# A change to a kernel

A Trainium2 kernel in raw Bass for eight cores. Each change is traced through the code before it is run; then its result is given, and at the end why.

## The inputs

From the reference program:

~~~python
kernel_name = 'mk_prb_d1_jaxref_1024_2b498a'
def setup_inputs(seed: int = 0):
    np.random.seed(seed)
    _w = jnp.asarray
    def _L0_attn_setup():
        import jax, jax.numpy as jnp
        import numpy as np
        B, S, D_IN, D_OUT = (4, 2048, 1024, 1024)
        key = jax.random.key(seed)
        ks = jax.random.split(key, 7)
        return {'X': jax.random.normal(ks[0], (B, S, D_IN), dtype=jnp.float32), 'Wq': jax.random.normal(ks[1], (D_IN, D_OUT), dtype=jnp.float32) * (1.0 / np.sqrt(D_IN)), 'bq': jax.random.normal(ks[2], (D_OUT,), dtype=jnp.float32) * 0.02, 'Wk': jax.random.normal(ks[3], (D_IN, D_OUT), dtype=jnp.float32) * (1.0 / np.sqrt(D_IN)), 'bk': jax.random.normal(ks[4], (D_OUT,), dtype=jnp.float32) * 0.02, 'Wv': jax.random.normal(ks[5], (D_IN, D_OUT), dtype=jnp.float32) * (1.0 / np.sqrt(D_IN)), 'bv': jax.random.normal(ks[6], (D_OUT,), dtype=jnp.float32) * 0.02}
    _L0_attn_in = _L0_attn_setup()
    def _L0_ffn_setup():
        import jax, jax.numpy as jnp
        import numpy as np
        EMB = 1024
        FF = 4 * EMB
        def _ternary(w):
            scale = jnp.maximum(jnp.mean(jnp.abs(w)), 1e-08)
            w_t = jnp.clip(jnp.round(w / scale), -1.0, 1.0)
            return w + jax.lax.stop_gradient(w_t - w)
        key = jax.random.key(seed)
        kx, k1, k2, kb1, kb2 = jax.random.split(key, 5)
        x = jax.random.normal(kx, (4, 2048, EMB), dtype=jnp.float32)
        lim1 = 1.0 / np.sqrt(EMB)
        lim2 = 1.0 / np.sqrt(FF)
        W1 = jax.random.uniform(k1, (FF, EMB), jnp.float32, -lim1, lim1)
        b1 = jax.random.uniform(kb1, (FF,), jnp.float32, -lim1, lim1)
        W2 = jax.random.uniform(k2, (EMB, FF), jnp.float32, -lim2, lim2)
        b2 = jax.random.uniform(kb2, (EMB,), jnp.float32, -lim2, lim2)
        return {'x': x, 'W1': W1, 'b1': b1, 'W2': W2, 'b2': b2}
    _L0_ffn_in = _L0_ffn_setup()
    _d = {
        "L0_attn_X": _L0_attn_in["X"],
        "L0_attn_Wq": _L0_attn_in["Wq"],
        "L0_attn_bq": _L0_attn_in["bq"],
        "L0_attn_Wk": _L0_attn_in["Wk"],
        "L0_attn_bk": _L0_attn_in["bk"],
        "L0_attn_Wv": _L0_attn_in["Wv"],
        "L0_attn_bv": _L0_attn_in["bv"],
        "L0_ffn_W1": _L0_ffn_in["W1"],
        "L0_ffn_b1": _L0_ffn_in["b1"],
        "L0_ffn_W2": _L0_ffn_in["W2"],
        "L0_ffn_b2": _L0_ffn_in["b2"],
    }
    _x0 = _d["L0_attn_X"]
    _d["L0_attn_X"] = jax.random.normal(jax.random.fold_in(jax.random.key(seed), 1), (16, 4096, 1024), dtype=_x0.dtype)
    del _x0
    return _d
~~~

## The kernel

This version passes the check below. Lines that stand in the diff are not repeated here, as marked.

~~~python
import numpy as np
import ml_dtypes
from contextlib import ExitStack
import concourse.bass as bass
import concourse.mybir as mybir
from concourse.bass_utils import run_bass_kernel_spmd
F32 = mybir.dt.float32
BF16 = mybir.dt.bfloat16
FP8 = mybir.dt.float8e4
AF = mybir.ActivationFunctionType
ALU = mybir.AluOpType
AX = mybir.AxisListType
D = 1024
FF = 4096
NJ = 8
NFT = 32
INV = 1.0 / 32.0
G = 8
NZ = 10
class Steps:
    def __init__(self, eng, sem):
        self.eng = eng
        self.sem = sem
        self.n = 0
    def mark(self, ins):
        ins.then_inc(self.sem, 1)
        self.n += 1
    def settle(self):
        self.eng.wait_ge(self.sem, self.n)
def build_program(nc, B, SEQ):
    NG = B * G
    NT = 4 * NG
    ROWS = B * SEQ
    assert SEQ == G * 512 and B == 2
    x_h = nc.dram_tensor("x", [ROWS, D], F32, kind="ExternalInput")
    wqt_h = nc.dram_tensor("wqt", [D, D], F32, kind="ExternalInput")
    wkt_h = nc.dram_tensor("wkt", [D, D], F32, kind="ExternalInput")
    wv_h = nc.dram_tensor("wv", [D, D], F32, kind="ExternalInput")
    w1t_h = nc.dram_tensor("w1t", [D, FF], F32, kind="ExternalInput")
    w2t_h = nc.dram_tensor("w2t", [FF, D], F32, kind="ExternalInput")
    bq_h = nc.dram_tensor("bq_l", [128, 8], F32, kind="ExternalInput")
    bk_h = nc.dram_tensor("bk_l", [128, 8], F32, kind="ExternalInput")
    b1_h = nc.dram_tensor("b1_l", [128, 32], F32, kind="ExternalInput")
    bv_h = nc.dram_tensor("bv_r", [1, D], F32, kind="ExternalInput")
    b2_h = nc.dram_tensor("b2_r", [1, D], F32, kind="ExternalInput")
    id_h = nc.dram_tensor("ident", [128, 128], BF16, kind="ExternalInput")
    tril_h = nc.dram_tensor("trilw", [128, 512], BF16, kind="ExternalInput")
    nmi_h = nc.dram_tensor("nm_init", [128, 32 * NZ], F32, kind="ExternalInput")
    zi_h = nc.dram_tensor("z_init", [128, 32 * NZ], F32, kind="ExternalInput")
    out_h = nc.dram_tensor("out", [ROWS, D], F32, kind="ExternalOutput")
    xs_h = nc.dram_tensor("xs", [G * 128, 4096], BF16, kind="Internal")
    ctx = ExitStack()
    def sb(name, shape, dt):
        return ctx.enter_context(nc.sbuf_tensor(name, shape, dt))
    def sem(name):
        return ctx.enter_context(nc.semaphore(name))
    xnt = sb("xnt", [128, G * 4096], BF16)
    w1s = sb("w1s", [128, NJ * FF], FP8)
    w2s = sb("w2s", [128, NFT * D], FP8)
    r1 = sb("r1", [128, 16384], BF16)
    r2 = sb("r2", [128, 9216], F32)
    r3 = sb("r3", [128, 2048], F32)
    b1l = sb("b1l", [128, 32], F32)
    bql = sb("bql", [128, 8], F32)
    bkl = sb("bkl", [128, 8], F32)
    bqb = sb("bqb", [128, 8], BF16)
    csb = sb("csb", [128, 8], F32)
    kap = sb("kap", [128, 1], F32)
    ident = sb("ident_sb", [128, 128], BF16)
    bst = sb("bst", [128, 4 * 12], F32)
    mv = sb("mv", [128, 4 * 2], F32)
    vpe = sb("vpe", [128, 4], F32)
    lnv = sb("lnv", [128, 4], F32)
    rstd = sb("rstd", [128, 4], F32)
    dd = sb("dd", [128, NT], F32)
    rr = sb("rr", [128, NT], F32)
    mrow = sb("mrow", [128, 32], F32)
    zrow = sb("zrow", [128, 32], F32)
    rz = sb("rz", [128, 32], F32)
    thr = sb("thr", [128, 4], F32)
    acc = sb("acc", [128, 64], F32)
    csum = sb("csum", [128, 2], F32)
    ones = sb("ones_sb", [128, 128], F32)
# ... lines 84 to 89 stand in the diff
    xld = r2[:, 0:4096]
    xnb = r2[:, 4096:6144].bitcast(BF16)
    stg = r2[:, 6144:9216]
    xo = r2[:, 0:5120]
    wv = r2[:, 5120:9216].bitcast(BF16)
    wbk = r3[:, 0:1024]
    trilw = r3[:, 1024:1280].bitcast(BF16)
    nm = r3[:, 1280:1280 + 32 * NZ]
    zc = r3[:, 1600:1600 + 32 * NZ]
    bvb = r3[:, 0:1024]
    b2b = r3[:, 1024:2048]
    ps = ctx.enter_context(nc.psum_tensor("ps", [128, 8 * 512], F32))
    def bank(b, w=512):
        return ps[:, b * 512:b * 512 + w]
# ... lines 104 to 112 stand in the diff
    d_wv = sem("d_wv")
    d_bb = sem("d_bb")
    d_xr = [sem(f"d_xr{i}") for i in range(8)]
    d_xo = [sem(f"d_xo{i}") for i in range(5)]
    d_out = [sem(f"d_out{i}") for i in range(5)]
    pe_t = sem("pe_t")
    pe_b = sem("pe_b")
    pe_a = sem("pe_a")
    pe_c = sem("pe_c")
    pe_q = sem("pe_q")
    pe_s = sem("pe_s")
    pe_r = sem("pe_r")
    pe_h = sem("pe_h")
# ... lines 126 to 131 stand in the diff
    a_q = sem("a_q")
    a_e = sem("a_e")
    a_abs = sem("a_abs")
    a_f = sem("a_f")
    a_h = sem("a_h")
    v_own = sem("v_own")
    v_bk = sem("v_bk")
    v_var = sem("v_var")
# ... lines 140 to 146 stand in the diff
    v_thr = sem("v_thr")
    v_w = sem("v_w")
    v_m = sem("v_m")
# ... lines 150 to 165 stand in the diff
            return w1t_h.ap()[j * 128:(j + 1) * 128, q * 1024:(q + 1) * 1024]
        return w2t_h.ap()[(k - 32) * 128:(k - 31) * 128, :]
    def w_dst(k):
# ... lines 169 to 200 stand in the diff
            sp.dma_start(xo[:, (k % 5) * 1024:(k % 5 + 1) * 1024], x_rows(q)).then_inc(d_xo[k % 5], 16)
        for k in range(5):
            load_xo(k)
        sp.wait_ge(v_fin, 2)
        sp.dma_start(bvb, bv_h.ap().to_broadcast([128, D])).then_inc(d_bb, 16)
        sp.dma_start(b2b, b2_h.ap().to_broadcast([128, D])).then_inc(d_bb, 16)
        for k in range(NT):
            q = 4 * order[k // 4] + k % 4
            sp.wait_ge(v_o, 2 * k + 2)
            sp.dma_start(out_h.ap()[q * 128:(q + 1) * 128, :], xo[:, (k % 5) * 1024:(k % 5 + 1) * 1024]
                         ).then_inc(d_out[k % 5], 16)
            if k % 4 == 3 and k // 4 < G:
                m = k // 4
                sp.wait_ge(pe_o, 2 * k + 2)
                sp.wait_ge(d_xs, 16 * G)
                sp.dma_start(xnt[:, m * 4096:(m + 1) * 4096], xs_h.ap()[m * 128:(m + 1) * 128, :]).then_inc(d_xr[m], 16)
            if k + 5 < NT:
                sp.wait_ge(d_out[k % 5], 16 * (k // 5 + 1))
                load_xo(k + 5)
# ... lines 220 to 243 stand in the diff
        for k in range(NT):
            gp.wait_ge(d_xo[k % 5], 16 * (k // 5 + 1))
            xt = xo[:, (k % 5) * 1024:(k % 5 + 1) * 1024]
            gp.tensor_tensor(xt, xt, b2b, ALU.add).then_inc(p_add, 1)
    def vector_prog(v):
# ... lines 249 to 258 stand in the diff
            own.settle()
            v.tensor_scalar(vpe[:], mv[:].rearrange("p (i k) -> p i k", k=2)[:, :, 1], 1e-5, None, ALU.add
                            ).then_inc(v_var, 1)
        def norm(n):
            v.wait_ge(a_rs, n + 1)
# ... lines 264 to 284 stand in the diff
                v.wait_ge(pe_t, q + 1)
                v.tensor_copy(slot[:, :, i * 128:(i + 1) * 128],
                              bank16(4 + q % 2).rearrange("p (j c) -> p j c", j=NJ)).then_inc(v_xt, 1)
        def term(n, m):
            b, g = divmod(n, G)
            c, qp = divmod(m - tb(n), 4)
            tile = 4 * g + qp
            w = 512 if c < g else (qp + 1) * 128
            src = bank(m % 4, w)
# ... lines 294 to 333 stand in the diff
            own.settle()
            own.mark(v.tensor_reduce(mrow[:], nm3, axis=AX.X, op=ALU.min))
            own.settle()
            v.tensor_tensor(nm3, nm3, mrow[:].unsqueeze(2).to_broadcast([128, 32, NZ]), ALU.subtract).then_inc(v_m, 1)
            v.wait_ge(a_f, b + 1)
            own.mark(v.tensor_tensor(zc, zc, nm, ALU.mult))
            own.settle()
            own.mark(v.tensor_reduce(zrow[:], zc3, axis=AX.X, op=ALU.add))
            own.settle()
            own.mark(v.reciprocal(rz[:], zrow[:]))
# ... lines 344 to 407 stand in the diff
        def rcol(k):
            c = 4 * order[k // 4] + k % 4
            return rr[:, c:c + 1]
        def xtile(k):
            return xo[:, (k % 5) * 1024:(k % 5 + 1) * 1024]
        def bias(k):
            v.wait_ge(p_add, k + 1)
            own.mark(v.scalar_tensor_tensor(xtile(k), bvb, rcol(k), xtile(k), ALU.mult, ALU.add))
        bias(0)
        for k in range(NT):
            v.wait_ge(pe_v, k + 1)
            own.settle()
            v.scalar_tensor_tensor(xtile(k), ps[:, 6 * 512:8 * 512], rcol(k), xtile(k), ALU.mult, ALU.add
                                   ).then_inc(v_v, 1)
            if k + 1 < NT:
                bias(k + 1)
            v.wait_ge(v_v, k + 1)
            for h in range(2):
                v.wait_ge(pe_o, 2 * k + h + 1)
                xh = xtile(k)[:, h * 512:(h + 1) * 512]
                v.tensor_tensor(xh, bank(2 * (k % 2) + h), xh, ALU.add).then_inc(v_o, 1)
    def scalar_prog(a):
        own = Steps(a, a_own)
        def rstds(n):
            a.wait_ge(v_var, n + 1)
            if n >= 1:
                a.wait_ge(v_xn, 4 * n)
            own.mark(a.activation(lnv[:], vpe[:], AF.Ln))
            own.settle()
            a.activation(rstd[:], lnv[:], AF.Exp, scale=-0.5).then_inc(a_rs, 1)
        def term(n, m):
            b, g = divmod(n, G)
            c, qp = divmod(m - tb(n), 4)
            w = 512 if c < g else (qp + 1) * 128
            col = (4 * g + qp) * NZ + (c if c < g else G)
            a.wait_ge(v_mx, m + 1)
# ... lines 444 to 495 stand in the diff
                a.wait_ge(pe_h, m + 1)
                a.activation(ht[:, f * 512:(f + 1) * 512], bank(4 + f % 2), AF.Gelu, bias=b1l[:, f:f + 1]).then_inc(a_h, 1)
    def tensor_prog(t):
        def transposes(n):
            for i in range(4):
                q = 4 * n + i
                t.wait_ge(v_xn, q + 1)
                if q >= 2:
                    t.wait_ge(v_xt, q - 1)
                for j in range(NJ):
                    k = t.transpose(bank16(4 + q % 2)[:, j * 128:(j + 1) * 128],
                                    xnb[:, i * 1024 + j * 128:i * 1024 + (j + 1) * 128], ident[:])
                k.then_inc(pe_t, 1)
        def queries(n):
            slot = (n % G) * 4096
# ... lines 511 to 516 stand in the diff
                    k = t.matmul(bank(6 + m % 2), aw[:, j * 1024 + e * 128:j * 1024 + (e + 1) * 128],
                                 xnt[:, slot + j * 512:slot + (j + 1) * 512], start=j == 0, stop=j == NJ - 1)
                k.then_inc(pe_q, 1)
        def scores(n, c):
            g = n % G
            for qp in range(4):
                m = tb(n) + 4 * c + qp
                w = 512 if c < g else (qp + 1) * 128
                if m >= 4:
                    t.wait_ge(a_e, m - 3)
                for j in range(NJ):
                    o = (n % 2) * 4096 + j * 512 + qp * 128
# ... lines 529 to 600 stand in the diff
            n = order[i]
            slot = (n % G) * 4096
            if n < G:
                t.wait_ge(d_xr[n], 16)
            for f in range(NFT):
                m = i * NFT + f
                if m >= 2:
                    t.wait_ge(a_h, m - 1)
                for j in range(NJ):
                    k = t.matmul(bank(4 + f % 2), w1s[:, j * FF + f * 128:j * FF + (f + 1) * 128],
                                 xnt[:, slot + j * 512:slot + (j + 1) * 512], start=j == 0, stop=j == NJ - 1)
                k.then_inc(pe_h, 1)
            for r in range(4):
                q = 4 * i + r
                if q == 0:
                    t.wait_ge(d_wv, 16)
                    t.wait_ge(a_e, tb(NG - 1) + 4 * G)
                else:
                    t.wait_ge(v_v, q)
                for h in range(2):
                    for j in range(NJ):
                        k = t.matmul(bank(6 + h), xnt[:, slot + j * 512 + r * 128:slot + j * 512 + (r + 1) * 128],
                                     wv[:, j * 1024 + h * 512:j * 1024 + (h + 1) * 512], start=j == 0, stop=j == NJ - 1)
                k.then_inc(pe_v, 1)
                if r == 0:
                    t.wait_ge(a_h, (i + 1) * NFT)
                for h in range(2):
                    if q >= 2:
                        t.wait_ge(v_o, 2 * (q - 2) + h + 1)
                    for f in range(NFT):
                        k = t.matmul(bank(2 * (q % 2) + h), ht[:, f * 512 + r * 128:f * 512 + (r + 1) * 128],
                                     w2s[:, f * 1024 + h * 512:f * 1024 + (h + 1) * 512], start=f == 0, stop=f == NFT - 1)
                    k.then_inc(pe_o, 1)
    blk = ctx.enter_context(nc.Block())
    blk.sync(sync_prog)
    blk.gpsimd(pool_prog)
    blk.vector(vector_prog)
    blk.scalar(scalar_prog)
    blk.tensor(tensor_prog)
    ctx.close()
    return nc
def _host_inputs(L0_attn_Wq, L0_attn_bq, L0_attn_Wk, L0_attn_bk, L0_attn_Wv, L0_attn_bv,
                 L0_ffn_W1, L0_ffn_b1, L0_ffn_W2, L0_ffn_b2):
    f32 = lambda a: np.ascontiguousarray(np.asarray(a, dtype=np.float32))
    trilw = np.ones((128, 512), dtype=ml_dtypes.bfloat16)
    trilw[:, 384:] = np.tril(np.ones((128, 128), dtype=ml_dtypes.bfloat16))
    nm_init = np.full((128, 32, NZ), 1e30, dtype=np.float32)
    z_init = np.zeros((128, 32, NZ), dtype=np.float32)
    for t in range(31):
        nm_init[:, t, NZ - 1] = 0.0
        z_init[:, t, NZ - 1] = 4096 - 128 * (t + 1)
    common = {
        "wqt": f32(np.asarray(L0_attn_Wq).T), "wkt": f32(np.asarray(L0_attn_Wk).T), "wv": f32(L0_attn_Wv),
        "w1t": f32(np.asarray(L0_ffn_W1).T), "w2t": f32(np.asarray(L0_ffn_W2).T),
        "bq_l": f32(np.asarray(L0_attn_bq).reshape(8, 128).T),
        "bk_l": f32(np.asarray(L0_attn_bk).reshape(8, 128).T),
        "b1_l": f32(np.asarray(L0_ffn_b1).reshape(32, 128).T),
        "bv_r": f32(np.asarray(L0_attn_bv).reshape(1, D)),
        "b2_r": f32(np.asarray(L0_ffn_b2).reshape(1, D)),
        "ident": np.eye(128, dtype=ml_dtypes.bfloat16),
        "trilw": trilw,
        "nm_init": nm_init.reshape(128, 32 * NZ),
        "z_init": z_init.reshape(128, 32 * NZ),
    }
    return common
def kernel(L0_attn_X, L0_attn_Wq, L0_attn_bq, L0_attn_Wk, L0_attn_bk,
           L0_attn_Wv, L0_attn_bv, L0_ffn_W1, L0_ffn_b1, L0_ffn_W2, L0_ffn_b2):
    NB, SEQ, _ = L0_attn_X.shape
    ncores = 8
    bpc = NB // ncores
    X = np.ascontiguousarray(np.asarray(L0_attn_X, dtype=np.float32)).reshape(NB * SEQ, D)
    common = _host_inputs(L0_attn_Wq, L0_attn_bq, L0_attn_Wk, L0_attn_bk, L0_attn_Wv,
                          L0_attn_bv, L0_ffn_W1, L0_ffn_b1, L0_ffn_W2, L0_ffn_b2)
    nc = bass.Bass("TRN2", target_bir_lowering=False)
    build_program(nc, bpc, SEQ)
    in_maps = []
    for c in range(ncores):
        m = dict(common)
        m["x"] = np.ascontiguousarray(X[c * bpc * SEQ:(c + 1) * bpc * SEQ, :])
        in_maps.append(m)
    res = run_bass_kernel_spmd(nc, in_maps, core_ids=list(range(ncores)))
    out = np.concatenate([np.asarray(r["out"]) for r in res.results], axis=0)
    return out.reshape(NB, SEQ, D)
~~~

## The check

Each version is built for the chip and then run in the instruction-level simulator with its race detector on. The run must end, and the outputs must be finite and agree with the reference within bounds. A version can fail by a data race, a semaphore race, a deadlock, NaN or inf, wrong values, a read of memory that it has not written, or a refusal by the build. The simulator fills memory that was never written with NaN and refuses most reads of bytes that still belong to an earlier tile.

## Change 1, to the kernel above

~~~diff
--- before.py
+++ after.py
@@ -84,6 +84,9 @@
     wq = w1s[:, 0:16384].bitcast(BF16)
     wk = w1s[:, 16384:32768].bitcast(BF16)
     bkb = w2s[:, 0:2048].bitcast(BF16)
+    wqf = xnt[:, 16384:32768].bitcast(F32)
+    wkf = [xnt[:, 8192:16384].bitcast(F32), w2s[:, 16384:32768].bitcast(F32)]
+    absb = w2s[:].bitcast(F32)
     aw = r1[:, 0:8192]
     qt = r1[:, 8192:16384]
     ht = r1
@@ -104,9 +107,11 @@
     def bank16(b):
         return ps[:, b * 512:(b + 1) * 512].bitcast(BF16)
     d_c = sem("d_c")
-    d_wq = [sem(f"d_wq{i}") for i in range(2)]
-    d_wk = [sem(f"d_wk{i}") for i in range(4)]
-    d_x = [sem(f"d_x{i}") for i in range(4)]
+    d_b = sem("d_b")
+    d_wq = [sem(f"d_wq{i}") for i in range(8)]
+    d_wk = [sem(f"d_wk{i}") for i in range(16)]
+    d_x = [sem(f"d_x{i}") for i in range(7)]
+    d_abs = [sem(f"d_abs{i}") for i in range(8)]
     d_stg = [sem(f"d_stg{i}") for i in range(3)]
     d_xs = sem("d_xs")
     d_ini = [sem("d_ini0"), sem("d_ini1")]
@@ -126,6 +131,8 @@
     pe_v = sem("pe_v")
     pe_o = sem("pe_o")
     a_own = sem("a_own")
+    a_wq = sem("a_wq")
+    a_dot = sem("a_dot")
     a_rs = sem("a_rs")
     a_a = sem("a_a")
     a_c = sem("a_c")
@@ -140,7 +147,8 @@
     v_xn = sem("v_xn")
     v_xt = sem("v_xt")
     v_wbk = sem("v_wbk")
-    v_dot = sem("v_dot")
+    v_wk = sem("v_wk")
+    v_kap = sem("v_kap")
     v_a = sem("v_a")
     v_mx = sem("v_mx")
     v_cs = sem("v_cs")
@@ -150,16 +158,20 @@
     v_fin = sem("v_fin")
     v_v = sem("v_v")
     v_o = sem("v_o")
+    p_wk = sem("p_wk")
+    p_dot = sem("p_dot")
     p_add = sem("p_add")
     def tb(n):
         b, g = divmod(n, G)
         return b * 4 * 36 + 2 * g * (g + 1)
-    def abs_tiles(m):
-        lo, hi = tb(1), tb(7)
-        return [k for k in range(64) if lo + k * (hi - 4 - lo) // 64 == m]
-    def tern_tiles(m):
-        lo, hi = tb(7) + 4, tb(15) + 24
-        return [k for k in range(64) if lo + k * (hi - lo) // 64 == m]
+    abs_terms = {}
+    for k in range(32):
+        abs_terms.setdefault(k * (tb(5) - 4) // 32, []).append(k)
+        abs_terms.setdefault(tb(5) + k * (tb(8) - tb(5) - 6) // 32, []).append(32 + k)
+    tern_terms = {}
+    tern_span = list(range(tb(5) + 1, tb(8) - 2)) + list(range(tb(11), tb(16) - 6))
+    for k in range(64):
+        tern_terms.setdefault(tern_span[k * len(tern_span) // 64], []).append(k)
     def w_src(k):
         if k < 32:
             j, q = divmod(k, 4)
@@ -169,32 +181,67 @@
         return w1s[:, k * 1024:(k + 1) * 1024] if k < 32 else w2s[:, (k - 32) * 1024:(k - 31) * 1024]
     def x_rows(q):
         return x_h.ap()[q * 128:(q + 1) * 128, :]
+    def x_slot(q):
+        return q % 7 if q < 28 else (q - 28) % 4
+    def x_use(q):
+        return q // 7 + 1 if q < 28 else 4 + (q - 28) // 4 + 1
+    def x_tile(q):
+        o = x_slot(q) * 1024 if x_slot(q) < 4 else 6144 + (x_slot(q) - 4) * 1024
+        return r2[:, o:o + 1024]
+    def ln_of(n):
+        g = n % G
+        if n + 3 < NG and n not in (G - 2, G - 1):
+            return [(n + 3, min(4, 4 * g + 4), min(8, 4 * g + 4))]
+        if n == G - 2:
+            return [(G + 1, 12, None)]
+        if n == G - 1:
+            return [(G + 1, None, 6), (G + 2, 20, 24)]
+        return []
+    def dots_in(n):
+        at = []
+        for m, _, kn in ln_of(n):
+            if kn is not None:
+                for i in range(4):
+                    k = kn + 4 + 2 * i
+                    if k < 4 * (n % G) + 4 and not (n == G - 1 and m == G + 2):
+                        at.append((4 * m + i, k))
+        return at
+    def dots_late(n):
+        early = [q for q, _ in dots_in(n)]
+        return [4 * m + i for m, _, kn in ln_of(n) if kn is not None for i in range(4) if 4 * m + i not in early]
+    A_REST = [(6, 0, 6), (7, 0, 7), (0, 1, 0), (1, 1, 1), (2, 1, 2), (3, 1, 3), (4, 1, 6), (5, 1, 7), (6, 1, 0), (7, 1, 1)]
     order = list(range(G, NG)) + list(range(G))
     def sync_prog(sp):
         def load_x(n):
-            for i in range(4):
-                q = 4 * n + i
-                if q >= 4:
-                    sp.wait_ge(v_dot, q - 3)
-                sp.dma_start(xld[:, i * 1024:(i + 1) * 1024], x_rows(q)).then_inc(d_x[i], 16)
-        load_x(0)
-        for dst, src in ((ident[:], id_h.ap()), (bql[:], bq_h.ap()), (bkl[:], bk_h.ap()), (b1l[:], b1_h.ap()),
-                         (trilw, tril_h.ap())):
-            sp.dma_start(dst, src).then_inc(d_c, 16)
+            for q in range(4 * n, 4 * n + 4):
+                if q >= 7:
+                    sp.wait_ge(a_dot, q - 7 + 1 if q < 32 else q - 4 + 1)
+                sp.dma_start(x_tile(q), x_rows(q)).then_inc(d_x[x_slot(q)], 16)
+        def keep(n):
+            sp.wait_ge(v_xt, 4 * n + 4)
+            sp.dma_start(xs_h.ap()[n * 128:(n + 1) * 128, :], xnt[:, n * 4096:(n + 1) * 4096]).then_inc(d_xs, 16)
+        for o in range(8):
+            sp.dma_start(wqf[:, o * 1024:(o + 1) * 1024], wqt_h.ap()[o * 128:(o + 1) * 128, :]).then_inc(d_wq[o], 16)
+        for o in range(8):
+            sp.dma_start(wkf[o // 4][:, (o % 4) * 1024 + 512:(o % 4) * 1024 + 1024],
+                         wkt_h.ap()[o * 128:(o + 1) * 128, 512:1024]).then_inc(d_wk[8 + o], 16)
         sp.dma_start(nm, nmi_h.ap()).then_inc(d_ini[0], 16)
         sp.dma_start(zc, zi_h.ap()).then_inc(d_ini[1], 16)
         load_x(1)
+        load_x(2)
+        keep(0)
+        keep(1)
+        load_x(3)
         for n in range(NG):
-            if n < G:
-                sp.wait_ge(v_xt, 4 * n + 4)
-                sp.dma_start(xs_h.ap()[n * 128:(n + 1) * 128, :], xnt[:, n * 4096:(n + 1) * 4096]).then_inc(d_xs, 16)
-            if n + 2 < NG:
-                load_x(n + 2)
+            if n + 2 < G:
+                keep(n + 2)
             if n == G - 1:
                 sp.wait_ge(v_fin, 1)
                 sp.dma_start(nm, nmi_h.ap()).then_inc(d_ini[0], 16)
                 sp.dma_start(zc, zi_h.ap()).then_inc(d_ini[1], 16)
-        sp.wait_ge(v_dot, NT)
+            if n + 4 < NG:
+                load_x(n + 4)
+        sp.wait_ge(a_dot, NT)
         sp.wait_ge(pe_t, NT)
         def load_xo(k):
             q = 4 * order[k // 4] + k % 4
@@ -220,24 +267,56 @@
         for s in range(5):
             sp.wait_ge(d_out[s], 16 * ((NT - 1 - s) // 5 + 1))
     def pool_prog(gp):
-        for i in range(2):
-            gp.dma_start(wq[:, i * 4096:(i + 1) * 4096].rearrange("p (o c) -> p o c", o=4),
-                         wqt_h.ap()[i * 512:(i + 1) * 512, :].rearrange("(o p) c -> p o c", p=128)).then_inc(d_wq[i], 16)
-        for i in range(4):
-            gp.dma_start(wk[:, i * 2048:(i + 1) * 2048].rearrange("p (o c) -> p o c", o=2),
-                         wkt_h.ap()[i * 256:(i + 1) * 256, :].rearrange("(o p) c -> p o c", p=128)).then_inc(d_wk[i], 16)
-        for k in range(128):
+        def products(n):
+            for i in range(4):
+                q = 4 * n + i
+                gp.wait_ge(v_xn, q + 1)
+                gp.tensor_tensor(x_tile(q), xnb[:, i * 1024:(i + 1) * 1024], wbk, ALU.mult).then_inc(p_dot, 1)
+        def load_abs(k):
+            if k >= 8:
+                gp.wait_ge(a_abs, k - 7)
+            gp.dma_start(absb[:, (k % 8) * 1024:(k % 8 + 1) * 1024], w_src(k)).then_inc(d_abs[k % 8], 16)
+        def load_tern(k):
             if k >= 3:
-                if k - 3 < 64:
-                    gp.wait_ge(a_abs, k - 2)
-                else:
-                    gp.wait_ge(v_w, k - 3 - 63)
-            else:
-                gp.wait_ge(d_wk[3], 16)
-            gp.dma_start(stg[:, (k % 3) * 1024:(k % 3 + 1) * 1024], w_src(k % 64)).then_inc(d_stg[k % 3], 16)
+                gp.wait_ge(v_w, k - 2)
+            gp.dma_start(stg[:, (k % 3) * 1024:(k % 3 + 1) * 1024], w_src(k)).then_inc(d_stg[k % 3], 16)
+        for dst, src in ((bql[:], bq_h.ap()), (bkl[:], bk_h.ap())):
+            gp.dma_start(dst, src).then_inc(d_b, 16)
+        for q in range(4):
+            gp.dma_start(x_tile(q), x_rows(q)).then_inc(d_x[q], 16)
+        for dst, src in ((ident[:], id_h.ap()), (b1l[:], b1_h.ap()), (trilw, tril_h.ap())):
+            gp.dma_start(dst, src).then_inc(d_c, 16)
+        for o in range(8):
+            gp.wait_ge(d_wk[8 + o], 16)
+            gp.tensor_copy(wk[:, o * 1024 + 512:(o + 1) * 1024],
+                           wkf[o // 4][:, (o % 4) * 1024 + 512:(o % 4) * 1024 + 1024]).then_inc(p_wk, 1)
+        gp.wait_ge(p_wk, 8)
+        gp.wait_ge(v_wk, 8)
+        gp.wait_ge(pe_b, 2)
+        for k in range(8):
+            load_abs(k)
+        gp.wait_ge(v_wbk, 1)
+        for n in range(3):
+            products(n)
+        for n in range(NG):
+            if n == 5:
+                gp.wait_ge(a_dot, 28)
+                for k in range(3):
+                    load_tern(k)
+            for k in range(4 * (n % G) + 5):
+                for m, _, kn in ln_of(n):
+                    if k == kn:
+                        products(m)
+                if k < 4 * (n % G) + 4:
+                    for i in abs_terms.get(tb(n) + k, []):
+                        if i + 8 < 64:
+                            load_abs(i + 8)
+                    for i in tern_terms.get(tb(n) + k, []):
+                        if i + 3 < 64:
+                            load_tern(i + 3)
         gp.wait_ge(v_w, 64)
         gp.wait_ge(pe_t, NT)
-        gp.wait_ge(v_dot, NT)
+        gp.wait_ge(a_dot, NT)
         gp.dma_start(wv.rearrange("p (j c) -> p j c", j=NJ),
                      wv_h.ap().rearrange("(j p) c -> p j c", p=128)).then_inc(d_wv, 16)
         gp.wait_ge(d_bb, 32)
@@ -249,10 +328,10 @@
         own = Steps(v, v_own)
         def stats(n):
             for i in range(4):
-                v.wait_ge(d_x[i], 16 * (n + 1))
+                q = 4 * n + i
+                v.wait_ge(d_x[x_slot(q)], 16 * x_use(q))
                 for h in range(2):
-                    own.mark(v.bn_stats(bst[:, i * 12 + h * 6:i * 12 + h * 6 + 6],
-                                        xld[:, i * 1024 + h * 512:i * 1024 + (h + 1) * 512]))
+                    own.mark(v.bn_stats(bst[:, i * 12 + h * 6:i * 12 + h * 6 + 6], x_tile(q)[:, h * 512:(h + 1) * 512]))
             own.settle()
             for i in range(4):
                 own.mark(v.bn_aggr(mv[:, 2 * i:2 * i + 2], bst[:, i * 12:(i + 1) * 12]))
@@ -264,21 +343,16 @@
             for i in range(4):
                 if n >= 1:
                     v.wait_ge(pe_t, 4 * (n - 1) + i + 1)
-                    v.wait_ge(v_dot, 4 * (n - 1) + i + 1)
-                v.tensor_scalar(xnb[:, i * 1024:(i + 1) * 1024], xld[:, i * 1024:(i + 1) * 1024], mv[:, 2 * i:2 * i + 1],
+                    v.wait_ge(p_dot, 4 * (n - 1) + i + 1)
+                v.tensor_scalar(xnb[:, i * 1024:(i + 1) * 1024], x_tile(4 * n + i), mv[:, 2 * i:2 * i + 1],
                                 rstd[:, i:i + 1], ALU.subtract, ALU.mult).then_inc(v_xn, 1)
-        def dots(n):
-            for i in range(4):
-                q = 4 * n + i
-                v.wait_ge(v_xn, q + 1)
-                v.scalar_tensor_tensor(xld[:, i * 1024:(i + 1) * 1024], xnb[:, i * 1024:(i + 1) * 1024], 1.0, wbk,
-                                       ALU.bypass, ALU.mult, accum_out=dd[:, q:q + 1]).then_inc(v_dot, 1)
-            v.wait_ge(v_dot, 4 * n + 4)
-            own.mark(v.tensor_scalar(dd[:, 4 * n:4 * n + 4], dd[:, 4 * n:4 * n + 4], kap[:, 0:1], None, ALU.add))
         def evac_t(n):
             g = n % G
             if n >= G:
                 v.wait_ge(d_xs, 16 * (g + 1))
+            elif n >= 2:
+                v.wait_ge(a_wq, 8)
+                v.wait_ge(p_wk, 8)
             slot = xnt[:, g * 4096:(g + 1) * 4096].rearrange("p (j c) -> p j c", j=NJ)
             for i in range(4):
                 q = 4 * n + i
@@ -294,40 +368,37 @@
             v.wait_ge(pe_s, m + 1)
             col = tile * NZ + (c if c < g else G)
             if c == g:
+                v.wait_ge(a_dot, 4 * n + qp + 1)
                 own.mark(v.scalar_tensor_tensor(src, src, dd[:, 4 * n + qp:4 * n + qp + 1], trilw[:, 512 - w:512],
                                                 ALU.add, ALU.mult))
                 own.settle()
             v.reduce_max(nm[:, col:col + 1], src, axis=AX.X, negate=True).then_inc(v_mx, 1)
         def ternary(k):
-            n = 64 + k
-            src = stg[:, (n % 3) * 1024:(n % 3 + 1) * 1024]
+            src = stg[:, (k % 3) * 1024:(k % 3 + 1) * 1024]
             w = k // 32
-            v.wait_ge(d_stg[n % 3], 16 * (n // 3 + 1))
+            v.wait_ge(d_stg[k % 3], 16 * (k // 3 + 1))
             own.mark(v.tensor_scalar(w_dst(k), src, thr[:, 2 * w + 1:2 * w + 2], None, ALU.is_lt,
                                  saturate=False))
             own.settle()
             v.scalar_tensor_tensor(w_dst(k), src, thr[:, 2 * w:2 * w + 1], w_dst(k), ALU.is_gt, ALU.subtract,
                                    saturate=False
                                    ).then_inc(v_w, 1)
-        def thresholds():
-            v.wait_ge(a_abs, 64)
-            for w in range(2):
-                v.reduce_sum(csum[:, w:w + 1], acc[:, 32 * w:32 * w + 32], axis=AX.X).then_inc(v_cs, 1)
-            v.wait_ge(pe_r, 1)
+        def thresholds(w):
+            v.wait_ge(a_abs, 32 * w + 32)
+            v.reduce_sum(csum[:, w:w + 1], acc[:, 32 * w:32 * w + 32], axis=AX.X).then_inc(v_cs, 1)
+            v.wait_ge(pe_r, w + 1)
             nw = float(FF * D)
-            for w in range(2):
-                own.mark(v.tensor_scalar(thr[:, 2 * w:2 * w + 1], bank(4)[:, w:w + 1], 0.5 / nw, 0.5e-8, ALU.mult, ALU.max))
-            own.settle()
-            for w in range(2):
-                v.tensor_scalar(thr[:, 2 * w + 1:2 * w + 2], thr[:, 2 * w:2 * w + 1], -1.0, None, ALU.mult
-                                ).then_inc(v_thr, 1)
-            v.wait_ge(v_thr, 2)
+            own.mark(v.tensor_scalar(thr[:, 2 * w:2 * w + 1], bank(4, 1), 0.5 / nw, 0.5e-8, ALU.mult, ALU.max))
+            own.settle()
+            v.tensor_scalar(thr[:, 2 * w + 1:2 * w + 2], thr[:, 2 * w:2 * w + 1], -1.0, None, ALU.mult).then_inc(v_thr, 1)
+            v.wait_ge(v_thr, w + 1)
         def final(b):
             nm3 = nm.rearrange("p (t k) -> p t k", k=NZ)
             zc3 = zc.rearrange("p (t k) -> p t k", k=NZ)
             last = tb(b * G + G - 1) + 4 * G
             v.wait_ge(v_mx, last)
             v.wait_ge(a_e, last)
+            v.wait_ge(a_dot, (b + 1) * 32)
             own.settle()
             own.mark(v.tensor_tensor(nm3[:, :, 0:G], nm3[:, :, 0:G],
                                      dd[:, b * 32:b * 32 + 32].unsqueeze(2).to_broadcast([128, 32, G]), ALU.subtract))
@@ -344,64 +415,57 @@
             own.settle()
             v.tensor_tensor(rr[:, b * 32:b * 32 + 32], zrow[:], rz[:], ALU.mult).then_inc(v_fin, 1)
         own.mark(v.memset(ones[:], 1.0))
-        stats(0)
-        v.wait_ge(d_c, 16 * 5)
+        v.wait_ge(d_b, 32)
         own.mark(v.tensor_copy(bqb[:], bql[:]))
         v.tensor_copy(bkb.rearrange("p (o m) -> p o m", o=NJ), bkl[:].unsqueeze(2).to_broadcast([128, NJ, 128])
                       ).then_inc(v_bk, 1)
+        for o in range(8):
+            v.wait_ge(d_wk[o], 16)
+            v.tensor_copy(wk[:, o * 1024:o * 1024 + 512], wkf[o // 4][:, (o % 4) * 1024:(o % 4) * 1024 + 512]
+                          ).then_inc(v_wk, 1)
+        stats(0)
+        v.wait_ge(pe_b, 2)
+        for h in range(2):
+            v.tensor_scalar(wbk[:, h * 512:(h + 1) * 512], bank(6 + h), INV, None, ALU.mult).then_inc(v_wbk, 1)
+        v.wait_ge(pe_a, 6)
+        v.tensor_scalar(aw[:, 5 * 1024:5 * 1024 + 512], bank(5), INV, None, ALU.mult).then_inc(v_a, 1)
         norm(0)
         evac_t(0)
-        v.wait_ge(pe_b, 2)
-        for h in range(2):
-            own.mark(v.tensor_scalar(wbk[:, h * 512:(h + 1) * 512], bank(6 + h), INV, None, ALU.mult))
-        own.mark(v.tensor_scalar(kap[:], bank(5, 1), INV, None, ALU.mult))
-        own.settle()
-        v.tensor_copy(mrow[:, 0:1], kap[:]).then_inc(v_wbk, 1)
-        dots(0)
         stats(1)
+        v.wait_ge(pe_c, 2)
+        v.tensor_scalar(kap[:], bank(2)[:, 8:9], INV / D, None, ALU.mult).then_inc(v_kap, 1)
         norm(1)
-        for h in range(2):
-            for dt in range(1, 8, 2):
-                v.wait_ge(pe_a, 8 * h + dt + 1)
-                v.tensor_scalar(aw[:, dt * 1024 + h * 512:dt * 1024 + (h + 1) * 512], bank(dt), INV, None, ALU.mult
-                                ).then_inc(v_a, 1)
         evac_t(1)
-        dots(1)
+        stats(2)
+        norm(2)
+        v.wait_ge(d_c, 16 * 3)
         v.wait_ge(d_ini[0], 16)
         for n in range(NG):
             g = n % G
-            off = 4 * g
             if n == G:
                 v.wait_ge(d_ini[0], 32)
-            for k in range(off + 5):
-                if n != G - 1 and n + 2 < NG:
-                    if k == min(2, off):
-                        stats(n + 2)
-                    if k == min(4, off):
-                        norm(n + 2)
-                    if k == off and n != G - 2:
-                        evac_t(n + 2)
-                if n == G - 1:
-                    if k == 8:
-                        evac_t(G)
-                        dots(G)
-                        stats(G + 1)
-                    if k == 10:
-                        norm(G + 1)
-                    if k == 20:
-                        evac_t(G + 1)
-                if k == off + 4:
+            for k in range(4 * g + 5):
+                if k == 0 and n + 2 < NG and n not in (G - 2, G - 1):
+                    evac_t(n + 2)
+                if n == G - 1 and k == 4:
+                    evac_t(G)
+                if n == G - 1 and k == 16:
+                    evac_t(G + 1)
+                for m, ks, kn in ln_of(n):
+                    if k == ks:
+                        stats(m)
+                    if k == kn:
+                        norm(m)
+                if k == 4 * g + 4:
                     break
                 term(n, tb(n) + k)
-                for t in tern_tiles(tb(n) + k):
-                    ternary(t)
-            if n == G - 2:
-                thresholds()
-            elif n == G - 1:
-                dots(G + 1)
+                for i in tern_terms.get(tb(n) + k, []):
+                    ternary(i)
+            if n == 4:
+                thresholds(0)
+            if n == G - 1:
                 final(0)
-            elif n + 2 < NG:
-                dots(n + 2)
+                thresholds(1)
         final(1)
         v.wait_ge(d_bb, 32)
         v.wait_ge(v_fin, 2)
@@ -444,52 +508,69 @@
             a.activation(bank(m % 4, w), bank(m % 4, w), AF.Exp, bias=nm[:, col:col + 1], accum_out=zc[:, col:col + 1]
                          ).then_inc(a_e, 1)
         def absolute(k):
-            src = stg[:, (k % 3) * 1024:(k % 3 + 1) * 1024]
-            a.wait_ge(d_stg[k % 3], 16 * (k // 3 + 1))
+            src = absb[:, (k % 8) * 1024:(k % 8 + 1) * 1024]
+            a.wait_ge(d_abs[k % 8], 16 * (k // 8 + 1))
             a.activation(src, src, AF.Abs, accum_out=acc[:, k:k + 1]).then_inc(a_abs, 1)
-        def queries(n):
+        def dot(q):
+            a.wait_ge(p_dot, q + 1)
+            a.activation(x_tile(q), x_tile(q), AF.Identity, bias=kap[:, 0:1], accum_out=dd[:, q:q + 1]).then_inc(a_dot, 1)
+        def queries(n, late):
             for e in range(8):
                 m = 8 * n + e
                 a.wait_ge(pe_q, m + 1)
                 a.activation(qt[:, (n % 2) * 4096 + e * 512:(n % 2) * 4096 + (e + 1) * 512], bank(6 + m % 2), AF.Identity,
                              bias=csb[:, e:e + 1]).then_inc(a_q, 1)
+                if e % 2 == 1 and e // 2 < len(late):
+                    dot(late[e // 2])
+        for o in range(8):
+            a.dma_start(wkf[o // 4][:, (o % 4) * 1024:(o % 4) * 1024 + 512], wkt_h.ap()[o * 128:(o + 1) * 128, 0:512]
+                        ).then_inc(d_wk[o], 16)
+        for o in range(8):
+            a.wait_ge(d_wq[o], 16)
+            a.activation(wq[:, o * 1024:(o + 1) * 1024], wqf[:, o * 1024:(o + 1) * 1024], AF.Copy).then_inc(a_wq, 1)
         rstds(0)
+        for i in range(5):
+            a.wait_ge(pe_a, i + 1)
+            a.activation(aw[:, i * 1024:i * 1024 + 512], bank(i), AF.Copy, scale=INV).then_inc(a_a, 1)
+        for i in range(10):
+            dt, h, b = A_REST[i]
+            a.wait_ge(pe_a, 6 + i + 1)
+            a.activation(aw[:, dt * 1024 + h * 512:dt * 1024 + (h + 1) * 512], bank(b), AF.Copy, scale=INV
+                         ).then_inc(a_a, 1)
+        a.wait_ge(pe_c, 1)
+        a.activation(csb[:], bank(2, 8), AF.Copy, scale=INV).then_inc(a_c, 1)
         rstds(1)
-        for h in range(2):
-            for dt in range(0, 8, 2):
-                a.wait_ge(pe_a, 8 * h + dt + 1)
-                a.activation(aw[:, dt * 1024 + h * 512:dt * 1024 + (h + 1) * 512], bank(dt), AF.Copy, scale=INV
-                             ).then_inc(a_a, 1)
-        a.wait_ge(pe_c, 1)
-        a.activation(csb[:], bank(0, 8), AF.Copy, scale=INV).then_inc(a_c, 1)
         a.wait_ge(a_c, 1)
-        queries(0)
-        queries(1)
+        a.wait_ge(v_kap, 1)
+        queries(0, [0, 1, 2, 3])
+        rstds(2)
+        queries(1, [4, 5, 6, 7])
         a.wait_ge(d_ini[1], 16)
         for n in range(NG):
             g = n % G
-            off = 4 * g
             if n == G:
                 a.wait_ge(d_ini[1], 32)
-            for k in range(off + 5):
-                if n != G - 1 and n + 2 < NG and k == min(2, off):
-                    rstds(n + 2)
-                if n == G - 1 and k == 8:
-                    rstds(G + 1)
-                if k == off + 4:
+            for k in range(4 * g + 5):
+                for m, ks, _ in ln_of(n):
+                    if k == ks:
+                        rstds(m)
+                if k == 4 * g + 4:
                     break
                 term(n, tb(n) + k)
-                for t in abs_tiles(tb(n) + k):
-                    absolute(t)
-            if n == G - 1:
-                queries(G)
-                queries(G + 1)
-            elif n != G - 2 and n + 2 < NG:
-                queries(n + 2)
+                for i in abs_terms.get(tb(n) + k, []):
+                    absolute(i)
+                for q, kd in dots_in(n):
+                    if kd == k:
+                        dot(q)
             if g == G - 1:
                 b = n // G
                 a.wait_ge(v_m, b + 1)
                 a.activation(nm, nm, AF.Exp, scale=-1.0).then_inc(a_f, 1)
+            if n == G - 1:
+                queries(G, dots_late(n))
+                queries(G + 1, [])
+            elif n != G - 2 and n + 2 < NG:
+                queries(n + 2, ([8, 9, 10, 11] if n == 0 else []) + dots_late(n))
         for i in range(NG):
             for f in range(NFT):
                 m = i * NFT + f
@@ -511,6 +592,12 @@
             t.wait_ge(v_xt, 4 * n + 4)
             for e in range(8):
                 m = 8 * n + e
+                if e == 4 and n == 0:
+                    transposes(1)
+                if e == 4 and n in (6, G):
+                    w = 0 if n == 6 else 1
+                    t.wait_ge(v_cs, w + 1)
+                    t.matmul(bank(4, 1), ones[:], csum[:, w:w + 1], start=True, stop=True).then_inc(pe_r, 1)
                 if m >= 2:
                     t.wait_ge(a_q, m - 1)
                 for j in range(NJ):
@@ -529,72 +616,71 @@
                     k = t.matmul(bank(m % 4, w), qt[:, o:o + 128], xnt[:, c * 4096 + j * 512:c * 4096 + j * 512 + w],
                                  start=j == 0, stop=j == NJ - 1)
                 k.then_inc(pe_s, 1)
-        t.wait_ge(d_c, 16 * 5)
-        transposes(0)
         t.wait_ge(v_bk, 1)
-        t.wait_ge(v_xt, 4)
-        for i in range(2):
-            t.wait_ge(d_wq[i], 16)
-        for h in range(2):
-            for o in range(NJ):
+        for o in range(NJ):
+            t.wait_ge(a_wq, o + 1)
+            t.wait_ge(v_wk, o + 1)
+            for h in range(2):
                 k = t.matmul(bank(6 + h), bkb[:, o * 128:(o + 1) * 128], wq[:, o * 1024 + h * 512:o * 1024 + (h + 1) * 512],
                              start=o == 0, stop=o == NJ - 1)
-        k.then_inc(pe_b, 1)
-        for o in range(NJ):
-            k = t.matmul(bank(5, 1), bkb[:, o * 128:(o + 1) * 128], bqb[:, o:o + 1], start=o == 0, stop=o == NJ - 1)
-        k.then_inc(pe_b, 1)
-        for o in range(NJ):
-            if o % 2 == 0:
-                t.wait_ge(d_wk[o // 2], 16)
-            for dt in range(8):
-                if o == 0 and dt == 5:
-                    t.wait_ge(v_wbk, 1)
+                if o == NJ - 1:
+                    k.then_inc(pe_b, 1)
+            for dt in range(6):
                 k = t.matmul(bank(dt), wq[:, o * 1024 + dt * 128:o * 1024 + (dt + 1) * 128], wk[:, o * 1024:o * 1024 + 512],
                              start=o == 0, stop=o == NJ - 1)
                 if o == NJ - 1:
                     k.then_inc(pe_a, 1)
-        for dt in range(8):
-            if dt % 2 == 0:
-                t.wait_ge(a_a, dt // 2 + 1)
+        t.wait_ge(p_wk, 8)
+        for i in range(10):
+            dt, h, b = A_REST[i]
+            if i < 2:
+                t.wait_ge(v_wbk, i + 1)
+            elif i < 6:
+                t.wait_ge(a_a, i - 1)
             else:
-                t.wait_ge(v_a, dt // 2 + 1)
+                t.wait_ge(a_a, 5 + i - 6 + 1)
             for o in range(NJ):
-                k = t.matmul(bank(dt), wq[:, o * 1024 + dt * 128:o * 1024 + (dt + 1) * 128],
-                             wk[:, o * 1024 + 512:o * 1024 + 1024], start=o == 0, stop=o == NJ - 1)
+                k = t.matmul(bank(b), wq[:, o * 1024 + dt * 128:o * 1024 + (dt + 1) * 128],
+                             wk[:, o * 1024 + h * 512:o * 1024 + (h + 1) * 512], start=o == 0, stop=o == NJ - 1)
             k.then_inc(pe_a, 1)
-        t.wait_ge(a_a, 5)
+            if i == 7:
+                t.wait_ge(d_c, 16 * 3)
+                t.wait_ge(v_a, 1)
+                t.wait_ge(a_a, 5)
+                transposes(0)
+        t.wait_ge(a_a, 5 + 4 + 1)
         for e in range(8):
             for o in range(NJ):
-                k = t.matmul(bank(0)[:, e:e + 1], wk[:, o * 1024 + e * 128:o * 1024 + (e + 1) * 128], bqb[:, o:o + 1],
+                k = t.matmul(bank(2)[:, e:e + 1], wk[:, o * 1024 + e * 128:o * 1024 + (e + 1) * 128], bqb[:, o:o + 1],
                              start=o == 0, stop=o == NJ - 1)
         k.then_inc(pe_c, 1)
-        t.wait_ge(a_a, 8)
-        t.wait_ge(v_a, 8)
-        transposes(1)
+        for o in range(NJ):
+            k = t.matmul(bank(2)[:, 8:9], bkb[:, o * 128:(o + 1) * 128], bqb[:, o:o + 1], start=o == 0, stop=o == NJ - 1)
+        k.then_inc(pe_c, 1)
+        t.wait_ge(a_a, 15)
         queries(0)
         queries(1)
         t.wait_ge(a_c, 1)
+        t.wait_ge(v_kap, 1)
         for n in range(NG):
             g = n % G
-            t.wait_ge(a_q, 8 * n + 8)
             for c in range(g + 1):
+                if c == 0 and n + 2 < NG and n not in (G - 2, G - 1):
+                    if n + 2 >= 7:
+                        t.wait_ge(v_thr, 1 if n < G else 2)
+                    transposes(n + 2)
                 if n == G - 1:
-                    if c == 2:
+                    if c == 1:
                         transposes(G)
-                    if c == 5:
+                    if c == 4:
                         transposes(G + 1)
-                elif n != G - 2 and n + 2 < NG and c == g:
-                    transposes(n + 2)
+                if c == 0:
+                    t.wait_ge(a_q, 8 * n + 8)
                 scores(n, c)
-            if n == G - 2:
-                t.wait_ge(v_cs, 2)
-                t.wait_ge(v_xt, 4 * G)
-                t.matmul(bank(4)[:, 0:2], ones[:], csum[:, 0:2], start=True, stop=True).then_inc(pe_r, 1)
-                t.wait_ge(v_thr, 2)
-            elif n == G - 1:
+            if n == G - 1:
                 queries(G)
                 queries(G + 1)
-            elif n + 2 < NG:
+            elif n != G - 2 and n + 2 < NG:
                 queries(n + 2)
         t.wait_ge(v_w, 64)
         for i in range(NG):
~~~

### Trace

1. Hunks in order.
- Views: `wqf` on xnt columns 16384–32767, `wkf` on xnt columns 8192–16383 and w2s bytes 16384–32767, `absb` on all of w2s.
- Semaphores: new d_b, d_wq x8, d_wk x16, d_x x7, d_abs, a_wq, a_dot, v_wk, v_kap, p_wk, p_dot; v_dot is gone.
- Helpers: `abs_terms`, `tern_terms`, `x_slot`, `x_tile`, `ln_of`, `dots_in`, `A_REST`.
- sync: HWDGE loads of wq and the upper wk halves; x loads gated by a_dot.
- gpsimd: casts, products into x tiles, abs and ternary loads.
- vector: stats and norm on x_tile, thresholds split per weight, new prologue, `kap` from bank 2 column 8.
- scalar: wq casts, `dot` into dd, A copies.
- tensor: new prologue order, `kap` matmul into bank 2 column 8, transposes moved.

2. Staging over xnt. `wqf` covers slots 4–7 and `wkf[0]` slots 2–3. Does evac_t(2) overwrite staging still being read? It has `v.wait_ge(a_wq, 8)` and `v.wait_ge(p_wk, 8)`, and the lower-half casts are earlier on the vector queue than the bn_stats whose increments `own.settle()` in stats(0) waits for. Slots 0 and 1 hold no staging. Closed by those two waits for wq and the upper halves, and by that `own.settle()` for the lower halves.

3. wbk halves. gpsimd waits `v_wbk` 1, though the vector engine increments it twice. Each product also waits `v_xn` q+1, incremented by norm(0), which is queued after both halves. The Trainium skill's PSUM page states that VectorE's queue is strict FIFO, and the earlier version's `bqb` write likewise reached TensorE through a later `v_bk` increment. The product operands are all in SBUF, legal for GpSimd. Closes.

4. Ring of x tiles. Slots 0–3 are r2 columns 0–4095, slots 4–6 columns 6144–9215; xnb lies between. Tile 27 is slot 6, use 4; tile 28 is slot 0, use 5, its load waits a_dot 22, covering tile 21; tile 32 waits a_dot 29, covering tile 28. Ternary staging shares slots 4–6 and starts after a_dot 28. Addresses and use counts agree.

5. bkb lifetime. `bkb = w2s[:, 0:2048].bitcast(BF16)`, so bytes 0–2047 of w2s. `absb` slot 0 is 1024 F32, bytes 0–4095, and therefore contains bkb. gpsimd runs `gp.wait_ge(p_wk, 8)`, `gp.wait_ge(v_wk, 8)`, `gp.wait_ge(pe_b, 2)`, then `load_abs(0)` through `load_abs(7)` with no further wait, since k < 8. Does pe_b 2 cover the last read of bkb? It is incremented at o = 7 for h = 0 and h = 1 in the first tensor loop. The removed code put the kap matmul before its second pe_b increment. The new one is `t.matmul(bank(2)[:, 8:9], bkb[:, o * 128:(o + 1) * 128], bqb[:, o:o + 1], ...)`, after the ten A_REST groups and the e loop. Its waits are `t.wait_ge(a_a, 10)` and earlier ones on v_bk, a_wq, v_wk, p_wk, v_wbk, a_a, d_c, v_a, v_xn and v_xt; none names d_abs, and gpsimd waits on no pe_c. The DMA write into bytes 0–4095 and these eight PE reads are unordered. In practice the write starts right after pe_b 2, so the matmul can take fp32 weight bits as bf16 biases. This is a race.

6. Is that matmul reached? A_REST i = 0, 1 wait v_wbk 1, 2; i = 2..5 wait a_a 1..4; i = 6..9 wait a_a 6..9. transposes(0) needs stats(0) on tiles 0–3, loaded by gpsimd without a_dot, then rstds(0) and norm(0). v_a 1 and a_a 5 free banks 5 and 4. evac_t(0) supplies v_xt. The a_a 10 wait is met by A_REST[4], which frees bank 2. So the kap matmul executes.

7. Bank 2 after the e loop. The eight csb columns end with pe_c 1, and scalar then does `a.activation(csb[:], bank(2, 8), ...)`. PE goes on with column 8 of the same bank, with no wait on a_c. The addresses are disjoint, but the Trainium skill's PSUM page says two engines on one bank and quadrant at once collide even at different columns. Vector reads column 8 after pe_c 2, without ordering against the scalar read either. A second unordered conflict.

8. Startup progress. stats(1) covers tiles 4–7. Tile 7 has x_slot 0 and x_use 2, so vector waits d_x[0] ≥ 32. sync loads tile 7 after `sp.wait_ge(a_dot, 1)`. The first a_dot increment is dot(0) inside queries(0, [0, 1, 2, 3]). Scalar places rstds(1) before that, and rstds(1) waits v_var 2, which comes only at the end of stats(1). v_kap 1, also awaited before queries(0), is likewise behind stats(1) on the vector queue. So stats(1) waits on tile 7, tile 7 on dot(0), and dot(0) on stats(1). No other code increments a_dot. This stalls on every schedule.

9. Order between the stall and the races. The kap matmul needs nothing from stats(1): PE issues it after a_a 10, while scalar and vector are still completing their first groups or blocked at tile 7. The conflicting DMA of abs slot 0 was already released by pe_b 2. Both accesses in step 5 therefore occur before the machine runs out of work, as does the csb read of step 7.

10. Remaining places. `INV / D` in kap, added over 1024 columns by the Identity accumulation, gives the former constant. The thresholds matmul sits at bank 4 inside queries(6) and queries(G), followed by v_thr waits before the next bank 4 transposes. Nothing here fails earlier.

11. Weighing. Two orderings are missing, the bkb overwrite and the bank 2 sharing, and both are exercised in the prologue. The tile 7 cycle is certain too, but it appears only once work is exhausted, after the racing accesses. The forecast is that the race detector reports the bkb or bank 2 conflict first, with the hang as the alternative.

Verdict before the run: it fails with a data race (chance of passing: 2 in 100).

### Result

The version failed with a data race.

~~~text
RaceCondition: Single-core race (core 0)
READ(w2s) without proper synchronization with prior op WRITE(w2s) that updates d_abs0 to 16, but this READ only waited on d_abs0 >= 0. The prior op is SDMA packets on SWDGE queue 0 (qPoolDynamic) engines 0,1,2,3,4,5,6,7,8,9,10,11,12,13,14,15 (#9 on engine 0).
Prior Instruction I-515 :  PL DMACopy out=[dt.float32@w2s_set:[[8192, 128], [1, 1024]]] in=[dt.float32@w1t_set:[[4096, 128], [1, 1024]]] queue=qPoolDynamic mode=Copy oob_is_err=True cce_op=AluOpType.bypass single_packet=False ant_dge_precooked=False  update:S[d_abs0]+=16
Current Instruction I-5950 :  PE Matmult out=[dt.float32@ps_set+1032:[[4096, 128], [1, 1]]] in=[dt.bfloat16@bqb_set:[[8, 128], [1, 1]], dt.bfloat16@w2s_set:[[16384, 128], [1, 128]]] start_tensor_calc=True stop_tensor_calc=False tile_size=(128, 128) tile_position=(0, 0) 
~~~

## Trying a fix

Step 5: I-515 is `load_abs(0)`, writing w2s and raising d_abs0 to 16; I-5950, writing ps+1032, is the `kap` matmul reading bkb, with d_abs0 >= 0. A repair gates `load_abs` on pe_c 2. Steps 7 and 8 hold; cycles recur at tiles 11 and 15, and `queries(2, ...)` drops dots 12–15.

~~~diff
--- before.py
+++ after.py
@@ -293,8 +293,8 @@
         gp.wait_ge(p_wk, 8)
         gp.wait_ge(v_wk, 8)
-        gp.wait_ge(pe_b, 2)
+        gp.wait_ge(pe_c, 2)
         for k in range(8):
             load_abs(k)
-        gp.wait_ge(v_wbk, 1)
+        gp.wait_ge(v_wbk, 2)
         for n in range(3):
             products(n)
@@ -432,7 +432,8 @@
         norm(0)
         evac_t(0)
+        v.wait_ge(pe_c, 2)
+        v.wait_ge(a_c, 1)
+        v.tensor_scalar(kap[:], bank(2)[:, 8:9], INV / D, None, ALU.mult).then_inc(v_kap, 1)
         stats(1)
-        v.wait_ge(pe_c, 2)
-        v.tensor_scalar(kap[:], bank(2)[:, 8:9], INV / D, None, ALU.mult).then_inc(v_kap, 1)
         norm(1)
         evac_t(1)
@@ -523,4 +524,6 @@
                 if e % 2 == 1 and e // 2 < len(late):
                     dot(late[e // 2])
+            for q in late[4:]:
+                dot(q)
         for o in range(8):
             a.dma_start(wkf[o // 4][:, (o % 4) * 1024:(o % 4) * 1024 + 512], wkt_h.ap()[o * 128:(o + 1) * 128, 0:512]
@@ -538,12 +541,13 @@
             a.activation(aw[:, dt * 1024 + h * 512:dt * 1024 + (h + 1) * 512], bank(b), AF.Copy, scale=INV
                          ).then_inc(a_a, 1)
-        a.wait_ge(pe_c, 1)
+        a.wait_ge(pe_c, 2)
         a.activation(csb[:], bank(2, 8), AF.Copy, scale=INV).then_inc(a_c, 1)
-        rstds(1)
         a.wait_ge(a_c, 1)
         a.wait_ge(v_kap, 1)
-        queries(0, [0, 1, 2, 3])
+        dot(0)
+        rstds(1)
+        queries(0, [1, 2, 3, 4])
         rstds(2)
-        queries(1, [4, 5, 6, 7])
+        queries(1, [5, 6, 7, 8])
         a.wait_ge(d_ini[1], 16)
         for n in range(NG):
@@ -571,5 +575,5 @@
                 queries(G + 1, [])
             elif n != G - 2 and n + 2 < NG:
-                queries(n + 2, ([8, 9, 10, 11] if n == 0 else []) + dots_late(n))
+                queries(n + 2, ([9, 10, 11] if n == 0 else []) + dots_late(n))
         for i in range(NG):
             for f in range(NFT):
~~~

The absolute-value loads now follow the last bkb read. Bank 2 passes from PE to scalar to vector. Dots 0, 4 and 8 precede `rstds(1)`, `rstds(2)` and `rstds(3)`, which frees tiles 7, 11 and 15, and `late[4:]` issues dots 13–15, so a_dot reaches 64. The pe_c wait needs no product, so it closes no cycle. A further prologue race hidden behind the early stop remains the main risk. Chance of passing: 71 in 100.

The patched version stopped with an error in the simulator.

~~~text
RuntimeError: Attempt to update semaphore #126 d_x0 but it's being used by a software dma
~~~

### A second try, on top of the first

The first try's race is gone, and another fault that it hid now shows. `d_x0` is `d_x[0]`. The change has `pool_prog` load tiles 0 to 3 with `.then_inc(d_x[q], 16)`, which are software DMAs. `load_x` then raises the same semaphores from SP: tile 7 has slot 0, so its load, released by a_dot 1, is the first to touch `d_x[0]` again. The message refuses that second kind of update. The old cycle had kept SP from reaching it. Tiles 8, 9 and 10 would meet the same refusal on `d_x[1]` to `d_x[3]`. One repair is to keep the two kinds of DMA on separate semaphores and recount the waits. Four new ones, `d_x[7]` to `d_x[10]`, leave each load on its queue. The other printed DMA semaphores each keep one kind.

~~~diff
--- before.py
+++ after.py
@@ -111,5 +111,5 @@
     d_wq = [sem(f"d_wq{i}") for i in range(8)]
     d_wk = [sem(f"d_wk{i}") for i in range(16)]
-    d_x = [sem(f"d_x{i}") for i in range(7)]
+    d_x = [sem(f"d_x{i}") for i in range(11)]
     d_abs = [sem(f"d_abs{i}") for i in range(8)]
     d_stg = [sem(f"d_stg{i}") for i in range(3)]
@@ -185,5 +185,5 @@
         return q % 7 if q < 28 else (q - 28) % 4
     def x_use(q):
-        return q // 7 + 1 if q < 28 else 4 + (q - 28) // 4 + 1
+        return (q // 7 + 1 if q < 28 else 4 + (q - 28) // 4 + 1) - (1 if q >= 4 and x_slot(q) < 4 else 0)
     def x_tile(q):
         o = x_slot(q) * 1024 if x_slot(q) < 4 else 6144 + (x_slot(q) - 4) * 1024
@@ -284,5 +284,5 @@
             gp.dma_start(dst, src).then_inc(d_b, 16)
         for q in range(4):
-            gp.dma_start(x_tile(q), x_rows(q)).then_inc(d_x[q], 16)
+            gp.dma_start(x_tile(q), x_rows(q)).then_inc(d_x[7 + q], 16)
         for dst, src in ((ident[:], id_h.ap()), (b1l[:], b1_h.ap()), (trilw, tril_h.ap())):
             gp.dma_start(dst, src).then_inc(d_c, 16)
@@ -330,5 +330,5 @@
             for i in range(4):
                 q = 4 * n + i
-                v.wait_ge(d_x[x_slot(q)], 16 * x_use(q))
+                v.wait_ge(d_x[x_slot(q) if q >= 4 else 7 + q], 16 * x_use(q))
                 for h in range(2):
                     own.mark(v.bn_stats(bst[:, i * 12 + h * 6:i * 12 + h * 6 + 6], x_tile(q)[:, h * 512:(h + 1) * 512]))
~~~

Tiles 0 to 3 now wait for 16 on their own semaphores. For slots 0 to 3 the later counts drop by one use: tile 7 waits for 16, tile 28 for 64 after tiles 7, 14 and 21. Slots 4 to 6 keep their counts. Four more semaphores are a small addition. Most of the main loop has not yet run under the detector, so a later race is the remaining risk. Chance of passing: 76 in 100.

The patched version passed the check.

The run shows that neither the reported race nor the refusal remains under the check, and that no cycle or dropped dot stops the program; the patched version was not run on a chip. No run tested alone the bank 2 order, the `dot` moves or `v_wbk` 2, which `v_xn` made redundant. It cures the fault, but Pool's wait also holds back slots 1 to 7 and `products(0)`, an overlap given up. One place that the patches leave as it was is `v.wait_ge(d_xs, 16 * (g + 1))`: the eight stores share one count, and a wait for part of it would be ambiguous with several in flight, but the run reported nothing there.

## Why change 1 failed

Bytes seen through two views may be rewritten only after their last read through the other view. That rests on the overlap of bkb with `absb` slot 0 in the code and on the unsynchronized read in the message. In the passing kernel the `kap` matmul made the second `pe_b` increment, and weights were staged in `stg`, not in `w2s`.

The second message gives another rule: a semaphore that a software DMA raises may not also be raised by a hardware one. Before the change all x tiles were loaded from SP.

On a chip the matmul would likely take weight bytes as `bkb`, giving a wrong `kap`; not run.

The trace in hindsight. Step 5 decided it, naming both accesses and the missing waits. Step 8 is right about a cycle through tile 7; no run showed that hang, and the patched version removes it by putting `dot(0)` before `rstds(1)` and the `kap` scaling before `stats(1)`. Step 7's bank 2 conflict is read from the code alone: no message reports it, and the patched version orders PE, scalar and vector there.

Step 4's slots and counts recount, tile 27 use 4 and tile 28 use 5, but the trace did not ask which engine raises each `d_x`, which the second message turned on. It also passed over the cycles through tiles 11 and 15 and the list of eight dots, of which `queries(2, ...)` issued four.

To carry over. When a change moves the last reader of a buffer past the semaphore that releases an overlapping view, check that the released writer waits for the new last read. When it moves some loads of a ring to another engine, check that each semaphore keeps one kind of DMA.
